# A change to a kernel

A Trainium2 kernel in raw Bass. Each change is traced through the code before it is run; then its result is given, and at the end why.

## The inputs

From the reference program:

~~~python
kernel_name = 'mk_vit_tower_cls_d1_tok_img768_r4_08d37b'
~~~

The reference program's inputs, by name, type and shape:

~~~text
x: float32 [16, 3, 96, 96]
cls_tok: float32 [1, 1, 192]
L0_tok_W: float32 [192, 768]
L0_tok_b: float32 [192]
L0_tok_ln_w: float32 [192]
L0_tok_ln_b: float32 [192]
L0_attn_down_W: float32 [192, 96]
L0_attn_down_b: float32 [96]
L0_attn_up_W: float32 [96, 192]
L0_attn_up_b: float32 [192]
L0_attn_f_in_W: float32 [96, 384]
L0_attn_f_conv_w: float32 [192, 4]
L0_attn_f_conv_b: float32 [192]
L0_attn_f_xproj_W: float32 [192, 56]
L0_attn_f_dt_W: float32 [24, 192]
L0_attn_f_dt_b: float32 [192]
L0_attn_f_A_log: float32 [192, 16]
L0_attn_f_D: float32 [192]
L0_attn_f_out_W: float32 [192, 96]
L0_attn_f_ln_g: float32 [96]
L0_attn_f_ln_b: float32 [96]
L0_attn_b_in_W: float32 [96, 384]
L0_attn_b_conv_w: float32 [192, 4]
L0_attn_b_conv_b: float32 [192]
L0_attn_b_xproj_W: float32 [192, 56]
L0_attn_b_dt_W: float32 [24, 192]
L0_attn_b_dt_b: float32 [192]
L0_attn_b_A_log: float32 [192, 16]
L0_attn_b_D: float32 [192]
L0_attn_b_out_W: float32 [192, 96]
L0_attn_b_ln_g: float32 [96]
L0_attn_b_ln_b: float32 [96]
L0_ffn_Wg: float32 [192, 8]
L0_ffn_W1: float32 [8, 192, 1024]
L0_ffn_W2: float32 [8, 512, 192]
~~~

## The kernel

This version passes the check below. Parts that the changes do not touch are left out, as marked.

~~~python
from contextlib import ExitStack
import numpy as np
import concourse.bass as bass
from concourse import mybir
ALU = mybir.AluOpType
ACT = mybir.ActivationFunctionType
AX = mybir.AxisListType
F32 = mybir.dt.float32
BF16 = mybir.dt.bfloat16
F16 = mybir.dt.float16
U32 = mybir.dt.uint32
P = 128
IMAGES, PATCH, SIDE = 16, 16, 6
SEQ = SIDE * SIDE + 1
N = IMAGES * SEQ
HALF = N // 2
TILES = -(-N // P)
NP_ = TILES * P
D = 192
DK = D // 2
PIX = 3 * PATCH * PATCH
PK = PIX // P
BN = 96
DI = 192
CH = 2 * DI
CC = CH // P
NS, TAPS, R = 16, 4, 24
E, TOP, H = 8, 2, 512
CAP = int(1.2 * N / E)
HC = H // P
KSLOTS = E * CAP
SLOTS = TOP * KSLOTS
EPS = 1e-5
SPLIT = 1024.0
QUADS = NS // 4
SEL = CC * NS
DT_BANK = (2, 0, 4)
B_AHEAD, COPY_AHEAD = 5, 2
FIRST = 0
DROP = 4096.0
C_W, C_B, C_DTB, C_D, C_A = 0, TAPS, TAPS + 1, TAPS + 2, TAPS + 3
CPAR = C_A + NS
R_TB, R_LW, R_UB, R_G = 0, D, 2 * D, 3 * D
RPAR = R_G + 2 * BN
W_DOWN, W_XS, W_Z, W_UP, W_G = 0, 2 * BN, 2 * BN + CH, 2 * BN + 2 * CH, 2 * BN + 2 * CH + D
W96 = W_G + 2 * E
K_PATCH, K_REAL, K_REV, K_BASE = 0, TILES, 2 * TILES, 2 * TILES + E
KCON = K_BASE + E
WARM = [7, 44, 2, 2, 12, 8, 20, 4, 24, 8, 16, 20, 4, 4]
XB, XC, XDT = 0, 2 * NS, 4 * NS
XROWS = XDT + 2 * R
def vit_mamba_moe(nc, a):
    with ExitStack() as ctx:
        def sb(name, shape, dt=F32):
            return ctx.enter_context(nc.sbuf_tensor(name, shape, dt))
        def sem(name):
            return ctx.enter_context(nc.semaphore(name))
        xT = sb("xT", [P, PK, NP_])
        tokW = sb("tokW", [P, PK, D])
        chanp = sb("chanp", [P, CC, CPAR])
        rowp = sb("rowp", [P, RPAR])
        base = sb("base", [P, TILES, D])
        kcon = sb("kcon", [P, KCON])
        col96 = sb("col96", [BN, 3])
        w96 = sb("w96", [BN, W96])
        xpw = sb("xpw", [P, CC, XROWS])
        dtw = sb("dtw", [P, CH])
        outw = sb("outw", [P, CC, BN])
        sel = sb("sel", [3 * 2 * NS, SEL, P], BF16)
        ident = sb("ident", [P, P])
        tri = sb("tri", [P, P], BF16)
        ones = sb("ones", [P, P], BF16)
        iota = sb("iota", [P, KSLOTS], F16)
# ... lines 74 to 92 left out
        mix = sb("mix", [P, 3, CC, N])
        u, dt, du = (mix[:, i] for i in range(3))
        ab, ex, lg = xs, th, xc
        xdt = sb("xdt", [P, N])
        bcr = sb("bcr", [4 * NS, N])
        bparts = sb("bparts", [6 * NS, N], BF16)
        cparts = sb("cparts", [6 * NS, N], BF16)
        negA = sb("negA", [P, CC * NS])
        dA = [sb(f"dA{i}", [P, N]) for i in range(2)]
        Bs = [sb(f"Bs{i}", [P, N]) for i in range(4)]
        dBu = [sb(f"dBu{i}", [P, N])[:] for i in range(2)] + [pix[:, (CC + i) * N:(CC + i + 1) * N] for i in range(2)]
# ... lines 104 to 136 left out
        back = flat[:, 2 * SLOTS:2 * SLOTS + TILES * TOP * D].rearrange("p (t k d) -> p t k d", t=TILES, k=TOP)
        thg = [dA[i][:, 0:4 * CAP].rearrange("p (q s) -> p q s", q=2) for i in range(2)]
        gt = [dBu[i][:, 0:4 * CAP].rearrange("p (q s) -> p q s", q=2) for i in range(2)]
        act_t = [sb(f"act{i}", [P, HC, 2 * CAP]) for i in range(2)]
# ... lines 141 to 143 left out
        ybuf = nc.dram_tensor("ybuf", (SLOTS + 1, D), F32, kind="Internal").ap()
        ps = ctx.enter_context(nc.psum_tensor("ps", [P, 8, 512], F32))
        def halves(b):
            return ps[:, b:b + 2, 0:HALF]
        def split(ap):
            return ap.rearrange("p (s c) -> p s c", s=2)
        def img(ap, lo, hi):
            return ap.rearrange("p (i t) -> p i t", t=SEQ)[:, :, lo:hi]
        s_px = [sem(f"pixels_loaded{k}") for k in range(PK)]
        s_par = sem("token_params_loaded")
# ... lines 154 to 187 left out
        s_hi = sem("high_parts")
        s_r1 = sem("first_rests")
        s_mid = sem("middle_parts")
# ... lines 191 to 195 left out
        s_dt = sem("dt_ready")
# ... lines 197 to 200 left out
        s_nA = sem("negA_ready")
        s_zero = sem("borders_zeroed")
# ... lines 203 to 205 left out
        s_C = [sem(f"C_in_psum{i}") for i in range(2)]
        s_Bs = [sem(f"B_copied{i}") for i in range(4)]
        s_dA = [sem(f"dA_ready{i}") for i in range(2)]
        s_dbu = [sem(f"dBu_ready{i}") for i in range(4)]
        s_scan = [sem(f"scan_done{i}") for i in range(2)]
        s_hc = [sem(f"hC_ready{i}") for i in range(2)]
# ... lines 212 to 252 left out
        def _(sp):
            for k in range(PK):
                sp.dma_start(xT[:, k, :], a["xT"][:, k, :]).then_inc(s_px[k], 16)
            sp.dma_start(base[:], a["base"]).then_inc(s_par, 16)
            sp.dma_start(ident[:], a["ident"]).then_inc(s_id, 16)
            sp.dma_start(xpw[:], a["xpw"]).then_inc(s_xpw, 16)
            sp.dma_start(sel[:], a["sel"]).then_inc(s_sel, 16)
            sp.dma_start(outw[:], a["outw"]).then_inc(s_late, 16)
            sp.dma_start(tri[:], a["tri"]).then_inc(s_route, 16)
            sp.dma_start(ones[:], a["ones"]).then_inc(s_route, 16)
            sp.dma_start(iota[:], a["iota"]).then_inc(s_route, 16)
            for i in range(2):
                sp.dma_start(w1s[i][:], a["W1"][i]).then_inc(s_w1[i], 16)
                sp.dma_start(w2s[i][:], a["W2"][i]).then_inc(s_w2[i], 16)
            sp.wait_ge(s_zr, 1)
            sp.dma_start(ybuf[SLOTS:SLOTS + 1, :], zrow[:]).then_inc(s_zs, 16)
            for i in range(2):
                sp.sem_inc(s_yst[i], 16)
            yv = ybuf[0:SLOTS, :].rearrange("(k e c) d -> e c k d", k=TOP, e=E)
            def load_up(e, slot, done):
                sp.wait_ge(s_hp[1], done)
                sp.dma_start(w1s[slot][:], a["W1"][bass.ds(e, 1)].rearrange("o p k h -> (o p) k h")).then_inc(s_w1[slot], 16)
            def load_down(e, slot):
                sp.dma_start(w2s[slot][:], a["W2"][bass.ds(e, 1)].rearrange("o p k h -> (o p) k h")).then_inc(s_w2[slot], 16)
            def store(e, slot, uses):
                sp.wait_ge(s_yec[slot], uses + 1)
                sp.dma_start(yv[bass.ds(e, 1)].rearrange("o c k d -> (o c) k d"), ye[slot][:]).then_inc(s_yst[slot], 16)
            load_up(2, 0, 1)
            with sp.Fori(0, E // 2 - 2) as j:
                for i in range(2):
                    load_up(j * 2 + (i + 3), 1 - i, j * 2 + (i + 2))
                    store(j * 2 + i, i, j + 1)
                    load_down(j * 2 + (i + 2), i)
            load_up(E - 1, 1, E - 2)
            for i in range(2):
                store(E - 4 + i, i, E // 2 - 1)
                load_down(E - 2 + i, i)
            for i in range(2):
                store(E - 2 + i, i, E // 2)
            for t in range(TILES):
                rows = min(P, N - t * P)
                sp.wait_ge(s_out, t + 1)
                sp.dma_start(a["out"][t * P:t * P + rows, :], back[0:rows, t, 0, :]).then_inc(s_fin, 16)
            sp.wait_ge(s_fin, 16 * TILES)
        @block.gpsimd
        def _(pool):
            nc.gpsimd.memset(dA[0][:], 0.0).then_inc(s_zero, 1)
            nc.gpsimd.memset(dA[1][:], 0.0).then_inc(s_zero, 1)
            nc.gpsimd.memset(g[:, :, N:], 0.0).then_inc(s_zero, 1)
            nc.gpsimd.memset(zrow[:], 0.0).then_inc(s_zr, 1)
            def rstd(n, cols):
                pool.wait_ge(s_var, n)
                nc.gpsimd.tensor_scalar(veps[:, :, 0:cols], mv[:, :, 0:cols, 1], EPS, None, ALU.add).then_inc(s_ve, 1)
                pool.wait_ge(s_ve, n)
                nc.gpsimd.tensor_tensor(rst[:, :, 0:cols], veps[:, :, 0:cols], halfpow[:, :, 0:cols], ALU.pow).then_inc(s_rs, 1)
            nc.gpsimd.memset(halfpow[:], -0.5).then_inc(s_hp5, 1)
            pool.wait_ge(s_hp5, 1)
            rstd(1, 1)
            rstd(2, 1)
            pool.wait_ge(s_rs, 2)
            pool.wait_ge(s_midc, 1)
            nc.gpsimd.tensor_tensor(cparts[4 * NS:6 * NS, :], bcr[XC:XDT, :], cparts[2 * NS:4 * NS, :], ALU.subtract).then_inc(s_loc, 1)
            pool.wait_ge(s_loc, 1)
            def pool_quad(c, q):
                for i in range(4):
                    pool.wait_ge(s_Bs[i], q + (c * QUADS + 1))
                    pool.wait_ge(s_scan[i % 2], q * 2 + (c * 8 + i // 2 + 1))
                    nc.gpsimd.tensor_tensor(dBu[i], du[:, c, :], Bs[i][:], ALU.mult).then_inc(s_dbu[i], 1)
            for i in range(4):
                pool.sem_inc(s_dbu[i], 1)
            for c in range(CC):
                pool.wait_ge(s_du, c + 1)
                if c == 0:
                    with pool.Fori(0, QUADS) as q:
                        pool_quad(c, q)
                else:
                    with pool.Fori(0, QUADS - 1) as q:
                        pool_quad(c, q)
                    if c == 1:
                        pool.wait_ge(s_lg, CC)
                        nc.gpsimd.memset(gR[:, :, N:], 0.0).then_inc(s_zero, 1)
                    pool.wait_ge(s_sz, CC)
                    pool.wait_ge(s_ysb, c)
                    if c == 1:
                        nc.gpsimd.tensor_tensor(g[:, 0, 0:N], ysb, sz[:, 0, :], ALU.mult).then_inc(s_gate, 1)
                    else:
                        nc.gpsimd.tensor_tensor(g[:, 1, 0:N], ysb, sz[:, 1, :], ALU.mult).then_inc(s_gate, 1)
                        nc.gpsimd.tensor_tensor(gR[:, 0, 0:N][:, ::-1], ysb, sz[:, 1, :], ALU.mult).then_inc(s_gate, 1)
                    pool_quad(c, QUADS - 1)
            rstd(3, 2)
            rstd(4, 1)
            pool.wait_ge(s_row, 1)
            pool.wait_ge(s_zs, 16)
            for i in range(2):
                pool.wait_ge(s_yst[i], 16 * (E // 2 + 1))
            for t in range(TILES):
                for k in range(TOP):
                    pool.indirect_dma_start(
                        out=back[:, t, k, :], out_offset=None, in_=ybuf,
                        in_offset=bass.IndirectOffsetOnAxis(ap=rowu[:, t, k:k + 1], axis=0)
                    ).then_inc(s_back[t], 16)
        @block.scalar
        def _(act):
            chain = [0]
            def link(ins):
                chain[0] += 1
                ins.then_inc(s_a, 1)
                act.wait_ge(s_a, chain[0])
# ... lines 361 to 369 left out
            act.wait_ge(s_zt, 3)
            nc.scalar.activation(znT[:, 512:1024], ps[0:DK, 6, :], ACT.Copy).then_inc(s_ztc, 1)
            nc.scalar.activation(znT[:, 1024:1280], ps[0:DK, 7, 0:256], ACT.Copy).then_inc(s_ztc, 1)
            act.wait_ge(s_hf, 1)
            nc.scalar.activation(hR[:], hF[:, ::-1], ACT.Copy).then_inc(s_hr, 1)
            act.wait_ge(s_hw, 1)
            for c in range(CC):
                act.wait_ge(s_xs, c + 1)
                link(nc.scalar.activation(split(xs[:, c, :]), halves(2 * c + 2), ACT.Copy))
                nc.scalar.activation(xc[:, c, :], xs[:, c, :], ACT.Identity, bias=halfw[:, c, TAPS:TAPS + 1],
                                     scale=halfw[:, c, TAPS - 1:TAPS]).then_inc(s_xc0, 1)
            for c in range(CC):
                act.wait_ge(s_xc, c + 1)
                nc.scalar.activation(th[:, c, :], xc[:, c, :], ACT.Tanh).then_inc(s_th, 1)
                act.wait_ge(s_zp, c + 1)
                nc.scalar.activation(split(sz[:, c, :]), halves(2 * c), ACT.Tanh, scale=0.5)
                nc.scalar.activation(split(zs[:, c, :]), halves(2 * c), ACT.Copy, scale=0.5).then_inc(s_zth, 1)
            act.preload_act_table_set("natural_log_exp_and_others")
            nc.scalar.activation(negA[:].rearrange("p (c n) -> p c n", c=CC), chanp[:, :, C_A:C_A + NS], ACT.Exp).then_inc(s_aexp, 1)
            act.wait_ge(s_xp, 1)
            nc.scalar.activation(split(xdt[XDT:XROWS, :]), ps[XDT:XROWS, 6:8, 0:HALF], ACT.Copy).then_inc(s_xdt, 1)
            nc.scalar.activation(split(bparts[2 * NS:4 * NS, :]), ps[XB:XC, 6:8, 0:HALF], ACT.Copy).then_inc(s_hi, 1)
            nc.scalar.activation(split(cparts[0:2 * NS, :]), ps[XC:XDT, 6:8, 0:HALF], ACT.Copy).then_inc(s_hi, 1)
            def log1p_exp(c):
                act.wait_ge(s_ab, c + 1)
                link(nc.scalar.activation(ex[:, c, :], ab[:, c, :], ACT.Exp, scale=-1.0))
                nc.scalar.activation(lg[:, c, :], ex[:, c, :], ACT.Ln, bias=1.0).then_inc(s_lg, 1)
            def copy_b(slot, uses):
                act.wait_ge(s_B[slot], uses)
                nc.scalar.activation(split(Bs[slot][:]), halves(2), ACT.Copy).then_inc(s_Bs[slot], 1)
            for c in range(CC):
                act.wait_ge(s_dtp, c + 1)
                nc.scalar.activation(split(ab[:, c, :]), halves(DT_BANK[c]), ACT.Abs, bias=chanp[:, c, C_DTB:C_DTB + 1]).then_inc(s_ab, 1)
                if c == 0:
                    act.wait_ge(s_r1, 1)
                    nc.scalar.activation(bparts[0:2 * NS, :], bcr[XB:XC, :], ACT.Copy).then_inc(s_mid, 1)
                    log1p_exp(0)
                    copy_b(0, 1)
            copy_b(1, 1)
            log1p_exp(1)
            for n in range(2, COPY_AHEAD):
                copy_b(n, 1)
            act.wait_ge(s_zero, 3)
            act.wait_ge(s_nA, 1)
            def act_quad(c, q, copies=4, between=None):
                for pair in range(2):
                    for i in range(2):
                        n = 2 * pair + i
                        act.wait_ge(s_scan[i], q * 2 + (c * 8 + pair + 2))
                        nc.scalar.activation(img(dA[i][:], 1, SEQ), img(dt[:, c, :], 1, SEQ), ACT.Exp,
                                             scale=negA[:, bass.ds(q * 4 + (c * NS + 2 * pair + i), 1)]).then_inc(s_dA[i], 1)
                        if n < copies:
                            uses = q + (c * QUADS + (n + COPY_AHEAD) // 4 + 1)
                            act.wait_ge(s_dbu[(n + COPY_AHEAD) % 4], uses)
                            copy_b((n + COPY_AHEAD) % 4, uses)
                    if pair == 0 and between:
                        between()
            for c in range(CC):
                act.wait_ge(s_dt, c + 1)
                act_quad(c, 0, between=(lambda: log1p_exp(2)) if c == 0 else None)
                with act.Fori(1, QUADS - (c == CC - 1)) as q:
                    act_quad(c, q)
            act_quad(CC - 1, QUADS - 1, copies=4 - COPY_AHEAD)
            act.preload_act_table_set("exp_and_others")
            act.wait_ge(s_rs, 3)
            act.wait_ge(s_yc, 1)
            for t in range(TILES):
                nc.scalar.activation(yn[:, t, BN:2 * BN], yn[:, t, BN:2 * BN], ACT.Copy, scale=rst[:, t, 1:2]).then_inc(s_yb, 1)
            act.wait_ge(s_yt, 4)
            nc.scalar.activation(yT[:, 0:512], ps[0:BN, 6, :], ACT.Identity, bias=bsum[:, 0:1]).then_inc(s_ytc, 1)
            act.wait_ge(s_yt, TILES)
            nc.scalar.activation(yT[:, 512:640], ps[0:BN, 7, 0:128], ACT.Identity, bias=bsum[:, 0:1]).then_inc(s_ytc, 1)
            act.wait_ge(s_xt, 3)
            nc.scalar.activation(xfT[:, 512:1024], ps[0:DK, 6, :], ACT.Copy).then_inc(s_xtc, 1)
            nc.scalar.activation(xfT[:, 1024:1280], ps[0:DK, 7, 0:256], ACT.Copy).then_inc(s_xtc, 1)
            nc.scalar.activation(xhi[:], zn[:], ACT.Copy, scale=SPLIT).then_inc(s_xh, 1)
            act.wait_ge(s_m, 1)
            nc.scalar.activation(em[:], dm[:], ACT.Exp).then_inc(s_em, 1)
            act.wait_ge(s_xrr, 1)
            nc.scalar.activation(xlo[:], xr[:], ACT.Copy).then_inc(s_xl, 1)
            for q in range(4):
                act.wait_ge(s_g, 2 * q + 1)
                cols = slice(q * SLOTS // 4, (q + 1) * SLOTS // 4)
                nc.scalar.activation(xgT[:, 0, cols], ps[0:DK, 4 + 2 * (q % 2), 0:SLOTS // 4], ACT.Copy,
                                     scale=1.0 / SPLIT).then_inc(s_gc[0], 1)
            for i in range(2):
                act.sem_inc(s_yec[i], 1)
            def gate_tanh(j, i):
                for s in range(2):
                    act.wait_ge(s_hp[s], j * 2 + (i + 1))
                    act.wait_ge(s_hg[s], j * 2 + (i + 1))
                    nc.scalar.activation(thg[s][:], ps[:, 2 * s:2 * s + 2, 2 * CAP:4 * CAP], ACT.Tanh,
                                         scale=0.5).then_inc(s_ht[s], 1)
            def copy_out(j, i):
                act.wait_ge(s_ye[i], j + 2)
                act.wait_ge(s_yst[i], j * 16 + 16)
                nc.scalar.activation(ye[i][:], ps[0:CAP, 4 + i, 0:TOP * D].rearrange("p (k d) -> p k d", k=TOP),
                                     ACT.Copy).then_inc(s_yec[i], 1)
            gate_tanh(0, 0)
            with act.Fori(0, E // 2 - 1) as j:
                gate_tanh(j, 1)
                copy_out(j, 0)
# ... lines 472 to 477 left out
        def _(dve):
            chain = [0]
            V = nc.vector
            V.memset(idle[:], 0.0).then_inc(s_idle, 1)
            def link(ins):
                chain[0] += 1
                ins.then_inc(s_v, 1)
                dve.wait_ge(s_v, chain[0])
            def step(ins):
                chain[0] += 1
                ins.then_inc(s_v, 1)
                return chain[0]
            def settle():
                dve.wait_ge(s_v, chain[0])
            def moments(cols, src, ready):
                for t in range(TILES):
                    ready(t)
                    for d in range(cols):
                        step(V.bn_stats(stats[:, t, d, :], src(t, d)))
                settle()
                for t in range(TILES):
                    for d in range(cols):
                        last = V.bn_aggr(mv[:, t, d, :], stats[:, t, d, :])
                last.then_inc(s_var, 1)
            dve.wait_ge(s_par, 48)
            done = []
            for t in range(TILES):
                dve.wait_ge(s_y, t + 1)
                done.append(step(V.scalar_tensor_tensor(h0[:, t, :], rowp[:, R_TB:R_TB + D], kcon[:, K_PATCH + t:K_PATCH + t + 1],
                                                        ps[:, t, 0:D], ALU.mult, ALU.add)))
            moments(1, lambda t, d: h0[:, t, :], lambda t: dve.wait_ge(s_v, done[t]))
            dve.wait_ge(s_var, 1)
            for t in range(TILES):
# ... lines 511 to 513 left out
            done = [step(V.scalar_tensor_tensor(h0[:, t, :], h0[:, t, :], rst[:, t, 0:1], base[:, t, :], ALU.mult, ALU.add))
                    for t in range(TILES)]
            moments(1, lambda t, d: h0[:, t, :], lambda t: dve.wait_ge(s_v, done[t]))
            dve.wait_ge(s_var, 2)
            dve.wait_ge(s_rs, 2)
# ... lines 519 to 521 left out
            dve.wait_ge(s_zn, TILES)
            step(V.tensor_tensor(h0[:], h0[:], rowp[:, None, R_UB:R_UB + D].broadcast_to([P, TILES, D]), ALU.add))
            dve.wait_ge(s_zt, 1)
            V.tensor_copy(znT[:, 0:512], ps[0:DK, 5, :]).then_inc(s_ztc, 1)
            dve.wait_ge(s_chp, 16)
            V.tensor_scalar(halfw[:], chanp[:, :, 0:TAPS + 1], 0.5, None, ALU.mult).then_inc(s_hw, 1)
            dve.wait_ge(s_w96, 32)
            step(V.tensor_tensor(bsum[:], col96[:, 1:2], col96[:, 2:3], ALU.add))
            dve.wait_ge(s_h, 1)
            V.tensor_scalar(split(hF[:]), ps[0:BN, 0:2, 0:HALF], col96[:, 0:1], None, ALU.add).then_inc(s_hf, 1)
            dve.wait_ge(s_hw, 1)
            def silu_u(c):
                dve.wait_ge(s_th, c + 1)
                V.scalar_tensor_tensor(u[:, c, :], th[:, c, :], 1.0, xc[:, c, :], ALU.add, ALU.mult).then_inc(s_u, 1)
            done = [0] * CC
            for c, k in ((0, 1), (0, 2), (1, 1), (0, 3), (1, 2), (2, 1), (1, 3), (2, 2), (2, 3)):
                if k == 1:
                    dve.wait_ge(s_xc0, c + 1)
                else:
                    dve.wait_ge(s_v, done[c])
                o = img(xc[:, c, :], k, SEQ)
                ins = V.scalar_tensor_tensor(o, img(xs[:, c, :], 0, SEQ - k), halfw[:, c, TAPS - 1 - k:TAPS - k], o,
                                             ALU.mult, ALU.add)
                if k < TAPS - 1:
                    done[c] = step(ins)
                else:
                    ins.then_inc(s_xc, 1)
            for c in range(CC):
                silu_u(c)
            for c in range(CC):
                dve.wait_ge(s_zth, c + 1)
                V.scalar_tensor_tensor(sz[:, c, :], sz[:, c, :], 1.0, zs[:, c, :], ALU.add, ALU.mult).then_inc(s_sz, 1)
            dve.wait_ge(s_hi, 1)
            V.tensor_tensor(split(bcr[XB:XC, :]), ps[XB:XC, 6:8, 0:HALF], split(bparts[2 * NS:4 * NS, :]), ALU.subtract).then_inc(s_r1, 1)
            dve.wait_ge(s_hi, 2)
            V.tensor_tensor(split(bcr[XC:XDT, :]), ps[XC:XDT, 6:8, 0:HALF], split(cparts[0:2 * NS, :]), ALU.subtract).then_inc(s_r1, 1)
            dve.wait_ge(s_aexp, 1)
            V.tensor_scalar(negA[:], negA[:], -1.0, None, ALU.mult).then_inc(s_nA, 1)
            dve.wait_ge(s_r1, 2)
            V.tensor_copy(cparts[2 * NS:4 * NS, :], bcr[XC:XDT, :]).then_inc(s_midc, 1)
            def step_size(c):
                dve.wait_ge(s_relu, c + 1)
                dve.wait_ge(s_lg, c + 1)
                V.tensor_tensor(dt[:, c, :], dt[:, c, :], lg[:, c, :], ALU.add).then_inc(s_dt, 1)
                dve.wait_ge(s_dt, c + 1)
                V.tensor_tensor(du[:, c, :], dt[:, c, :], u[:, c, :], ALU.mult).then_inc(s_du, 1)
            for c in range(CC):
                dve.wait_ge(s_ab, c + 1)
                V.tensor_scalar(split(dt[:, c, :]), halves(DT_BANK[c]), chanp[:, c, C_DTB:C_DTB + 1], 0.0, ALU.add, ALU.max).then_inc(s_relu, 1)
                if c == 0:
                    dve.wait_ge(s_mid, 1)
                    V.tensor_tensor(bparts[4 * NS:6 * NS, :], bcr[XB:XC, :], bparts[0:2 * NS, :], ALU.subtract).then_inc(s_lo, 1)
                    step_size(0)
            dve.wait_ge(s_zero, 3)
            for i in range(2):
                dve.sem_inc(s_scan[i], 2)
                dve.sem_inc(s_hc[i], 1)
            def sum_out(c):
                for i in range(2):
                    dve.wait_ge(s_acc[i], 8 * (c + 1) + 1)
                if c > 0:
                    dve.wait_ge(s_gate, 2 * c - 1)
                V.scalar_tensor_tensor(split(ysb), split(u[:, c, :]), chanp[:, c, C_D:C_D + 1], halves(0),
                                       ALU.mult, ALU.add).then_inc(s_ysb, 1)
            def dve_quad(c, q):
                for pair in range(2):
                    uses = q * 2 + (c * 8 + pair)
                    for i in range(2):
                        dve.wait_ge(s_dA[i], uses + 1)
                        dve.wait_ge(s_dbu[2 * pair + i], q + (c * QUADS + 2))
                        dve.wait_ge(s_hc[i], uses + 1)
                        V.tensor_tensor_scan(hs[i][:], dA[i][:], dBu[2 * pair + i], 0.0, ALU.mult, ALU.add).then_inc(s_scan[i], 1)
                    if q is FIRST and c == 0:
                        step_size(pair + 1)
                    if pair == 0 and q is FIRST and c > 0:
                        sum_out(c - 1)
                    for i in range(2):
                        dve.wait_ge(s_C[i], uses + 1)
                        dve.wait_ge(s_acc[i], uses + 1)
                        dve.wait_ge(s_scan[i], uses + 3)
                        V.tensor_tensor(split(hc[i][:]), split(hs[i][:]), halves(4 + 2 * i), ALU.mult).then_inc(s_hc[i], 1)
            for c in range(CC):
                dve_quad(c, FIRST)
                with dve.Fori(1, QUADS) as q:
                    dve_quad(c, q)
            dve.wait_ge(s_sz, CC)
            dve.wait_ge(s_zero, 4)
            sum_out(CC - 1)
            dve.wait_ge(s_ysb, CC)
            V.tensor_tensor(gR[:, 1, 0:N][:, ::-1], ysb, sz[:, 2, :], ALU.mult).then_inc(s_gr, 1)
            o_of = lambda t, d: ps[:, t // 2 * 2 + d, (t % 2) * BN:(t % 2 + 1) * BN]
            moments(2, o_of, lambda t: dve.wait_ge(s_o, min(t // 2 * 2 + 2, TILES)))
            dve.wait_ge(s_var, 3)
            for d in (1, 0):
                for t in range(TILES):
                    ins = V.scalar_tensor_tensor(yn[:, t, d * BN:(d + 1) * BN], o_of(t, d), mv[:, t, d, 0:1],
                                                 rowp[:, R_G + d * BN:R_G + (d + 1) * BN], ALU.subtract, ALU.mult)
                    if d == 0 or t < TILES - 1:
                        step(ins)
                    else:
                        ins.then_inc(s_yc, 1)
            settle()
            dve.wait_ge(s_rs, 3)
            for t in range(TILES):
                dve.wait_ge(s_yb, t + 1)
                V.scalar_tensor_tensor(yn[:, t, 0:BN], yn[:, t, 0:BN], rst[:, t, 0:1], yn[:, t, BN:2 * BN],
                                       ALU.mult, ALU.add).then_inc(s_yn, 1)
            done = []
            for t in range(TILES):
                dve.wait_ge(s_up, min(t // 2 * 2 + 2, TILES))
                done.append(step(V.tensor_tensor(h0[:, t, :], h0[:, t, :], ps[:, t // 2, (t % 2) * D:(t % 2 + 1) * D], ALU.add)))
            moments(1, lambda t, d: h0[:, t, :], lambda t: dve.wait_ge(s_v, done[t]))
            dve.wait_ge(s_var, 4)
            dve.wait_ge(s_rs, 4)
# ... lines 636 to 641 left out
            V.scalar_tensor_tensor(xr[:], zn[:], SPLIT, xhi[:], ALU.mult, ALU.subtract).then_inc(s_xrr, 1)
            rev = kcon[:, None, K_REV:K_REV + E].broadcast_to([P, TILES, E])
            real = kcon[:, K_REAL:K_REAL + TILES].rearrange("p (t o) -> p t o", o=1).broadcast_to([P, TILES, E])
            dve.wait_ge(s_lgp, 1)
# ... lines 646 to 660 left out
            dve.wait_ge(s_em, 1)
            link(V.tensor_scalar(wts[:, 1, :], em[:], 1.0, None, ALU.add))
            link(V.reciprocal(wts[:, 0, :], wts[:, 1, :]))
            step(V.tensor_tensor(wts[:, 1, :], em[:], wts[:, 0, :], ALU.mult))
# ... lines 665 to 667 left out
            for k in range(TOP):
                link(V.tensor_tensor(psel[:, :, k, :], ohm[:, k], kcon[:, None, K_BASE:K_BASE + E].broadcast_to([P, TILES, E]), ALU.mult))
            link(V.tensor_reduce(eb[:], psel[:], AX.X, ALU.add))
            link(V.scalar_tensor_tensor(slot[:], pos[:], -1.0, eb[:], ALU.add, ALU.add))
# ... lines 672 to 674 left out
            for k in range(TOP):
                for t in range(TILES):
                    V.tensor_scalar(disp[:, t, k * KSLOTS:(k + 1) * KSLOTS], iota[:], slot[:, t, k:k + 1], None,
                                    ALU.is_equal).then_inc(s_disp, 1)
            link(V.tensor_scalar(row[:], slot[:], 0.0, None, ALU.max))
            link(V.tensor_scalar(row[:, :, 1], row[:, :, 1], float(KSLOTS), None, ALU.add))
            link(V.tensor_scalar(row[:], row[:], float(SLOTS), None, ALU.min))
            V.tensor_copy(rowu[:], row[:]).then_inc(s_row, 1)
            for q in range(4):
                dve.wait_ge(s_g, 2 * q + 2)
                cols = slice(q * SLOTS // 4, (q + 1) * SLOTS // 4)
                V.tensor_scalar(xgT[:, 1, cols], ps[0:DK, 5 + 2 * (q % 2), 0:SLOTS // 4], 1.0 / SPLIT, None,
                                ALU.mult).then_inc(s_gc[1], 1)
            for i in range(2):
                dve.sem_inc(s_hg[i], 1)
                dve.sem_inc(s_act[i], 1)
            with dve.Fori(0, E // 2) as j:
                for i in range(2):
                    for s in range(2):
                        dve.wait_ge(s_ht[s], j * 2 + i + 1)
                        V.scalar_tensor_tensor(gt[s][:], thg[s][:], 1.0, ps[:, 2 * s:2 * s + 2, 2 * CAP:4 * CAP],
                                               ALU.add, ALU.mult).then_inc(s_hg[s], 1)
                        dve.wait_ge(s_hg[s], j * 2 + i + 2)
                        dve.wait_ge(s_ye[i], j + 1)
                        V.scalar_tensor_tensor(act_t[i][:, 2 * s:2 * s + 2, :], gt[s][:], 0.5,
                                               ps[:, 2 * s:2 * s + 2, 0:2 * CAP], ALU.mult, ALU.mult).then_inc(s_act[s], 1)
            for t in range(TILES):
                dve.wait_ge(s_back[t], 16 * TOP)
                link(V.scalar_tensor_tensor(h0[:, t, :], back[:, t, 0, :], wts[:, 0, t:t + 1], h0[:, t, :], ALU.mult, ALU.add))
                V.scalar_tensor_tensor(back[:, t, 0, :], back[:, t, 1, :], wts[:, 1, t:t + 1], h0[:, t, :],
                                       ALU.mult, ALU.add).then_inc(s_out, 1)
        @block.tensor
        def _(pe):
            mm = nc.tensor.matmul
            def keep_warm(count, bank):
                with pe.Fori(0, -(-count // 4)) as _:
                    for _ in range(min(count, 4)):
                        mm(ps[:, bank, :], idle[:, 0:P], idle[:], start=True, stop=True)
            pe.wait_ge(s_idle, 1)
            keep_warm(WARM[0], 7)
            for k in range(PK):
                pe.wait_ge(s_px[k], 32)
                for t in range(TILES):
                    last = mm(ps[:, t, 0:D], xT[:, k, t * P:(t + 1) * P], tokW[:, k, :], start=k == 0, stop=k == PK - 1)
                    if k == PK - 1:
                        last.then_inc(s_y, 1)
            def transpose_rows(ready, done):
                for q in range(2 * TILES):
                    k, t = divmod(q, TILES)
                    pe.wait_ge(ready, t + 1 if k == 0 else TILES)
                    last = nc.tensor.transpose(ps[0:DK, 5 + q // 4, (q % 4) * P:(q % 4 + 1) * P],
                                               zn[:, t, k * DK:(k + 1) * DK], ident[:])
                    if q % 4 == 3 or q == 2 * TILES - 1:
                        last.then_inc(done, 1)
            pe.wait_ge(s_id, 16)
            keep_warm(WARM[1], 7)
            transpose_rows(s_zn, s_zt)
            keep_warm(WARM[2], 4)
            pe.wait_ge(s_w96, 32)
            pe.wait_ge(s_ztc, 3)
# ... lines 735 to 740 left out
            def in_proj(col, bank, c, done):
                for lo, hi, src in parts[c]:
                    for h in range(2):
                        last = mm(ps[lo:hi, bank + h, 0:HALF], w96[:, col + c * P + lo:col + c * P + hi],
                                  src[:, h * HALF:(h + 1) * HALF], start=True, stop=True)
                last.then_inc(done, 1)
            keep_warm(WARM[3], 4)
            pe.wait_ge(s_hf, 1)
            in_proj(W_XS, 2, 0, s_xs)
# ... lines 750 to 756 left out
            pe.wait_ge(s_xpw, 16)
            pe.wait_ge(s_xc0, 3)
            keep_warm(WARM[4], 6)
            for c in range(CC):
                pe.wait_ge(s_u, c + 1)
                for h in range(2):
                    last = mm(ps[0:XROWS, 6 + h, 0:HALF], xpw[:, c, :], u[:, c, h * HALF:(h + 1) * HALF],
                              start=c == 0, stop=c == CC - 1)
            last.then_inc(s_xp, 1)
            pe.wait_ge(s_zth, 2)
            keep_warm(WARM[5], 2)
            pe.wait_ge(s_dtw, 16)
            pe.wait_ge(s_xdt, 1)
            for c in range(CC):
                pe.wait_ge(s_zth, max(DT_BANK[c] // 2, c - 1) + 1)
                for h in range(2):
                    last = mm(ps[:, DT_BANK[c] + h, 0:HALF], dtw[XDT:XROWS, c * P:(c + 1) * P],
                              xdt[XDT:XROWS, h * HALF:(h + 1) * HALF], start=True, stop=True)
                last.then_inc(s_dtp, 1)
            def bcast(bank, parts, idx, done):
                for h in range(2):
                    last = mm(ps[:, bank + h, 0:HALF], sel[:, idx, :].rearrange("p o m -> p (o m)"),
                              parts[:, h * HALF:(h + 1) * HALF], start=True, stop=True)
                last.then_inc(done, 1)
            pe.wait_ge(s_sel, 16)
            pe.wait_ge(s_lo, 1)
            pe.wait_ge(s_relu, 1)
            bcast(2, bparts, slice(0, 1), s_B[0])
            for k in range(1, B_AHEAD):
                pe.wait_ge(s_Bs[(k - 1) % 4], (k - 1) // 4 + 1)
                bcast(2, bparts, slice(k, k + 1), s_B[k % 4])
                if k == 1:
                    pe.wait_ge(s_loc, 1)
                    pe.wait_ge(s_relu, CC)
                if k < 3:
                    bcast(2 + 2 * k, cparts, slice(k - 1, k), s_C[k - 1])
                if k == 2:
                    keep_warm(WARM[13], 0)
            for i in range(2):
                pe.sem_inc(s_acc[i], 1)
            def pe_quad(c, q, more_b=4, more_c=4):
                for i in range(4):
                    pe.wait_ge(s_hc[i % 2], q * 2 + (c * 8 + i // 2 + 2))
                    for h in range(2):
                        last = mm(ps[:, h, 0:HALF], ident[:], hc[i % 2][:, h * HALF:(h + 1) * HALF],
                                  start=q is FIRST and i == 0, stop=False, skip_group_check=True)
                    last.then_inc(s_acc[i % 2], 1)
                    if i < more_c:
                        bcast(4 + 2 * (i % 2), cparts, bass.ds(q * 4 + (c * NS + i + 2), 1), s_C[i % 2])
                    if i < more_b:
                        pe.wait_ge(s_Bs[(i + B_AHEAD - 1) % 4], q + (c * QUADS + (i + B_AHEAD - 1) // 4 + 1))
                        bcast(2, bparts, bass.ds(q * 4 + (c * NS + i + B_AHEAD), 1), s_B[(i + B_AHEAD) % 4])
            for c in range(CC):
                if c > 0:
                    pe.wait_ge(s_ysb, c)
                pe_quad(c, FIRST)
                with pe.Fori(1, QUADS - 2 * (c == CC - 1)) as q:
                    pe_quad(c, q)
            pe_quad(CC - 1, QUADS - 2, more_b=8 - B_AHEAD)
            pe_quad(CC - 1, QUADS - 1, more_b=0, more_c=2)
            keep_warm(WARM[12], 2)
            pe.wait_ge(s_late, 16)
            pe.wait_ge(s_gate, 3)
            pe.wait_ge(s_zero, 4)
            pe.wait_ge(s_gr, 1)
            for t in range(TILES):
                rows = slice(t * P, (t + 1) * P)
                of, ob = (ps[:, t // 2 * 2 + d, (t % 2) * BN:(t % 2 + 1) * BN] for d in range(2))
                mm(of, g[:, 0, rows], outw[:, 0, :], start=True, stop=False)
                mm(of, g[0:64, 1, rows], outw[0:64, 1, :], start=False, stop=True)
                mm(ob, gR[:, 1, rows], outw[:, 2, :], start=True, stop=False)
                mm(ob, gR[64:P, 0, rows], outw[64:P, 1, :], start=False, stop=True).then_inc(s_o, 1)
            keep_warm(WARM[6], 6)
            for t in range(TILES):
                pe.wait_ge(s_yn, t + 1)
                nc.tensor.transpose(ps[0:BN, 6 + t // 4, (t % 4) * P:(t % 4 + 1) * P], yn[:, t, 0:BN],
                                    ident[:]).then_inc(s_yt, 1)
            keep_warm(WARM[7], 5)
            pe.wait_ge(s_ytc, 2)
            for t in range(TILES):
                mm(ps[:, t // 2, (t % 2) * D:(t % 2 + 1) * D], yT[:, t * P:(t + 1) * P], w96[:, W_UP:W_UP + D],
                   start=True, stop=True).then_inc(s_up, 1)
            keep_warm(WARM[8], 5)
            transpose_rows(s_x2, s_xt)
            keep_warm(WARM[9], 3)
            pe.wait_ge(s_xtc, 3)
            for t in range(TILES):
# ... lines 844 to 846 left out
            last.then_inc(s_lgp, 1)
            keep_warm(WARM[10], 3)
            pe.wait_ge(s_route, 48)
            pe.wait_ge(s_oh, 1)
            for t in range(TILES):
                for b in range(t + 1):
                    last = mm(ps[:, 5, t * TOP * E:(t + 1) * TOP * E], tri[:] if b == t else ones[:],
                              ohb[:, b].rearrange("p k e -> p (k e)"), start=b == 0, stop=b == t)
            last.then_inc(s_pos, 1)
            keep_warm(WARM[11], 3)
            pe.wait_ge(s_xl, 1)
            for q in range(4):
                pe.wait_ge(s_disp, TILES if q < 2 else TILES * TOP)
                if q == 0:
                    pe.wait_ge(s_row, 1)
# ... lines 862 to 873 left out
            for i in range(2):
                pe.sem_inc(s_ye[i], 1)
            def up(j, i):
                pe.wait_ge(s_w1[i], j * 16 + 16)
                for s in range(2):
                    pe.wait_ge(s_act[s], j * 2 + (i + 1))
                    for q in range(2 * s, 2 * s + 2):
                        for half in range(2):
                            for k in range(2):
                                src = xgT[:, k, :].rearrange("p (k e c) -> p e k c", k=TOP, e=E)[:, bass.ds(j * 2 + i, 1)]
                                col = half * H + q * P
                                last = mm(ps[:, q, half * 2 * CAP:(half + 1) * 2 * CAP].rearrange("p (k c) -> p k c", k=TOP),
# ... lines 886 to 888 left out
            def down(j, i):
                pe.wait_ge(s_w2[i], j * 16 + 16)
                pe.wait_ge(s_yec[i], j + 1)
                for s in range(2):
                    pe.wait_ge(s_act[s], j * 2 + (i + 2))
                for k in range(TOP):
                    for q in range(HC):
                        last = mm(ps[0:CAP, 4 + i, k * D:(k + 1) * D], act_t[i][:, q, k * CAP:(k + 1) * CAP],
                                  w2s[i][:, q, :], start=q == 0, stop=q == HC - 1)
                last.then_inc(s_ye[i], 1)
            up(0, 0)
            with pe.Fori(0, E // 2 - 1) as j:
                up(j, 1)
                down(j, 0)
# ... lines 903 to 907 left out
def kernel(**inputs):
    import concourse.bacc as bacc
    import ml_dtypes
    from concourse.bass_utils import run_bass_kernel_spmd
    I = {k: np.asarray(v) for k, v in inputs.items()}
    f32 = np.float32
    def both(name):
        v = np.concatenate([I["L0_attn_f_" + name], I["L0_attn_b_" + name]], axis=0)
        return v.reshape((CC, P) + v.shape[1:]).swapaxes(0, 1)
    x = I["x"].reshape(IMAGES, 3, SIDE, PATCH, SIDE, PATCH).transpose(1, 3, 5, 0, 2, 4).reshape(PIX, IMAGES, SEQ - 1)
    xT = np.zeros((PIX, NP_), f32)
# ... lines 919 to 927 left out
    def rows96(w):
        return w.reshape(2, DK, -1).transpose(1, 0, 2).reshape(DK, -1)
# ... lines 930 to 947 left out
    kcon = np.concatenate([((tok < N) & (tok % SEQ > 0)), tok < N, np.tile(E - np.arange(E), (P, 1)),
                           np.tile(CAP * np.arange(E), (P, 1))], axis=1).astype(f32)
    at = np.arange(P)
    arrays = {
# ... lines 952 to 961 left out
        "iota": np.tile(np.arange(KSLOTS), (P, 1)).astype(np.float16),
# ... lines 963 to 967 left out
    aps = {k: nc.dram_tensor(k + "_dram", v.shape, mybir.dt.from_np(v.dtype), kind="ExternalInput").ap()
           for k, v in arrays.items()}
    aps["out"] = nc.dram_tensor("out_dram", (N, D), F32, kind="ExternalOutput").ap()
# ... lines 971 to 974 left out
~~~

## The check

Each version is built for the chip and then run in the instruction-level simulator with its race detector on. The run must end, and the outputs must be finite and agree with the reference within bounds. A version can fail by a data race, a semaphore race, a deadlock, NaN or inf, wrong values, a read of memory that it has not written, or a refusal by the build. The simulator fills memory that was never written with NaN and refuses most reads of bytes that still belong to an earlier tile.

## Change 1, to the kernel above

~~~diff
--- before.py
+++ after.py
@@ -35,7 +35,7 @@
 QUADS = NS // 4
 SEL = CC * NS
 DT_BANK = (2, 0, 4)
-B_AHEAD, COPY_AHEAD = 5, 2
+B_AHEAD, COPY_AHEAD = 6, 3
 FIRST = 0
 DROP = 4096.0
 C_W, C_B, C_DTB, C_D, C_A = 0, TAPS, TAPS + 1, TAPS + 2, TAPS + 3
@@ -46,7 +46,7 @@
 W96 = W_G + 2 * E
 K_PATCH, K_REAL, K_REV, K_BASE = 0, TILES, 2 * TILES, 2 * TILES + E
 KCON = K_BASE + E
-WARM = [7, 44, 2, 2, 12, 8, 20, 4, 24, 8, 16, 20, 4, 4]
+WARM = [7, 44, 2, 2, 12, 8, 20, 4, 24, 8, 16, 20, 4, 2, 2, 0, 4, 4, 4]
 XB, XC, XDT = 0, 2 * NS, 4 * NS
 XROWS = XDT + 2 * R
 def vit_mamba_moe(nc, a):
@@ -397,36 +397,43 @@
             def copy_b(slot, uses):
                 act.wait_ge(s_B[slot], uses)
                 nc.scalar.activation(split(Bs[slot][:]), halves(2), ACT.Copy).then_inc(s_Bs[slot], 1)
-            for c in range(CC):
+            def step_size_abs(c):
                 act.wait_ge(s_dtp, c + 1)
                 nc.scalar.activation(split(ab[:, c, :]), halves(DT_BANK[c]), ACT.Abs, bias=chanp[:, c, C_DTB:C_DTB + 1]).then_inc(s_ab, 1)
-                if c == 0:
-                    act.wait_ge(s_r1, 1)
-                    nc.scalar.activation(bparts[0:2 * NS, :], bcr[XB:XC, :], ACT.Copy).then_inc(s_mid, 1)
-                    log1p_exp(0)
-                    copy_b(0, 1)
+            def decay(c, q, n):
+                i = n % 2
+                act.wait_ge(s_scan[i], q * 2 + (c * 8 + n // 2 + 2))
+                nc.scalar.activation(img(dA[i][:], 1, SEQ), img(dt[:, c, :], 1, SEQ), ACT.Exp,
+                                     scale=negA[:, bass.ds(q * 4 + (c * NS + n), 1)]).then_inc(s_dA[i], 1)
+            def next_b(c, q, n):
+                uses = q + (c * QUADS + (n + COPY_AHEAD) // 4 + 1)
+                act.wait_ge(s_dbu[(n + COPY_AHEAD) % 4], uses)
+                copy_b((n + COPY_AHEAD) % 4, uses)
+            def act_quad(c, q, first=0, copies=4):
+                for n in range(first, 4):
+                    decay(c, q, n)
+                    if n < copies:
+                        next_b(c, q, n)
+            step_size_abs(0)
+            act.wait_ge(s_r1, 1)
+            nc.scalar.activation(bparts[0:2 * NS, :], bcr[XB:XC, :], ACT.Copy).then_inc(s_mid, 1)
+            log1p_exp(0)
+            copy_b(0, 1)
+            act.wait_ge(s_zero, 3)
+            act.wait_ge(s_nA, 1)
+            act.wait_ge(s_dt, 1)
+            decay(0, 0, 0)
             copy_b(1, 1)
-            log1p_exp(1)
+            step_size_abs(1)
+            step_size_abs(2)
             for n in range(2, COPY_AHEAD):
                 copy_b(n, 1)
-            act.wait_ge(s_zero, 3)
-            act.wait_ge(s_nA, 1)
-            def act_quad(c, q, copies=4, between=None):
-                for pair in range(2):
-                    for i in range(2):
-                        n = 2 * pair + i
-                        act.wait_ge(s_scan[i], q * 2 + (c * 8 + pair + 2))
-                        nc.scalar.activation(img(dA[i][:], 1, SEQ), img(dt[:, c, :], 1, SEQ), ACT.Exp,
-                                             scale=negA[:, bass.ds(q * 4 + (c * NS + 2 * pair + i), 1)]).then_inc(s_dA[i], 1)
-                        if n < copies:
-                            uses = q + (c * QUADS + (n + COPY_AHEAD) // 4 + 1)
-                            act.wait_ge(s_dbu[(n + COPY_AHEAD) % 4], uses)
-                            copy_b((n + COPY_AHEAD) % 4, uses)
-                    if pair == 0 and between:
-                        between()
+            next_b(0, 0, 0)
             for c in range(CC):
                 act.wait_ge(s_dt, c + 1)
-                act_quad(c, 0, between=(lambda: log1p_exp(2)) if c == 0 else None)
+                act_quad(c, 0, first=c == 0)
+                if c < CC - 1:
+                    log1p_exp(c + 1)
                 with act.Fori(1, QUADS - (c == CC - 1)) as q:
                     act_quad(c, q)
             act_quad(CC - 1, QUADS - 1, copies=4 - COPY_AHEAD)
@@ -565,6 +572,9 @@
                 V.tensor_tensor(dt[:, c, :], dt[:, c, :], lg[:, c, :], ALU.add).then_inc(s_dt, 1)
                 dve.wait_ge(s_dt, c + 1)
                 V.tensor_tensor(du[:, c, :], dt[:, c, :], u[:, c, :], ALU.mult).then_inc(s_du, 1)
+            for i in range(2):
+                dve.sem_inc(s_scan[i], 2)
+                dve.sem_inc(s_hc[i], 1)
             for c in range(CC):
                 dve.wait_ge(s_ab, c + 1)
                 V.tensor_scalar(split(dt[:, c, :]), halves(DT_BANK[c]), chanp[:, c, C_DTB:C_DTB + 1], 0.0, ALU.add, ALU.max).then_inc(s_relu, 1)
@@ -573,9 +583,6 @@
                     V.tensor_tensor(bparts[4 * NS:6 * NS, :], bcr[XB:XC, :], bparts[0:2 * NS, :], ALU.subtract).then_inc(s_lo, 1)
                     step_size(0)
             dve.wait_ge(s_zero, 3)
-            for i in range(2):
-                dve.sem_inc(s_scan[i], 2)
-                dve.sem_inc(s_hc[i], 1)
             def sum_out(c):
                 for i in range(2):
                     dve.wait_ge(s_acc[i], 8 * (c + 1) + 1)
@@ -591,8 +598,6 @@
                         dve.wait_ge(s_dbu[2 * pair + i], q + (c * QUADS + 2))
                         dve.wait_ge(s_hc[i], uses + 1)
                         V.tensor_tensor_scan(hs[i][:], dA[i][:], dBu[2 * pair + i], 0.0, ALU.mult, ALU.add).then_inc(s_scan[i], 1)
-                    if q is FIRST and c == 0:
-                        step_size(pair + 1)
                     if pair == 0 and q is FIRST and c > 0:
                         sum_out(c - 1)
                     for i in range(2):
@@ -602,8 +607,11 @@
                         V.tensor_tensor(split(hc[i][:]), split(hs[i][:]), halves(4 + 2 * i), ALU.mult).then_inc(s_hc[i], 1)
             for c in range(CC):
                 dve_quad(c, FIRST)
-                with dve.Fori(1, QUADS) as q:
+                with dve.Fori(1, QUADS - 1) as q:
                     dve_quad(c, q)
+                if c < CC - 1:
+                    step_size(c + 1)
+                dve_quad(c, QUADS - 1)
             dve.wait_ge(s_sz, CC)
             dve.wait_ge(s_zero, 4)
             sum_out(CC - 1)
@@ -707,6 +715,8 @@
         def _(pe):
             mm = nc.tensor.matmul
             def keep_warm(count, bank):
+                if count == 0:
+                    return
                 with pe.Fori(0, -(-count // 4)) as _:
                     for _ in range(min(count, 4)):
                         mm(ps[:, bank, :], idle[:, 0:P], idle[:], start=True, stop=True)
@@ -778,20 +788,22 @@
                     last = mm(ps[:, bank + h, 0:HALF], sel[:, idx, :].rearrange("p o m -> p (o m)"),
                               parts[:, h * HALF:(h + 1) * HALF], start=True, stop=True)
                 last.then_inc(done, 1)
+            pe.wait_ge(s_hi, 2)
+            pe.wait_ge(s_r1, 2)
+            keep_warm(WARM[13], 7)
             pe.wait_ge(s_sel, 16)
             pe.wait_ge(s_lo, 1)
             pe.wait_ge(s_relu, 1)
             bcast(2, bparts, slice(0, 1), s_B[0])
             for k in range(1, B_AHEAD):
+                keep_warm(WARM[13 + k], 7 if k < 3 else 0)
                 pe.wait_ge(s_Bs[(k - 1) % 4], (k - 1) // 4 + 1)
                 bcast(2, bparts, slice(k, k + 1), s_B[k % 4])
-                if k == 1:
+                if k == 2:
                     pe.wait_ge(s_loc, 1)
                     pe.wait_ge(s_relu, CC)
-                if k < 3:
-                    bcast(2 + 2 * k, cparts, slice(k - 1, k), s_C[k - 1])
-                if k == 2:
-                    keep_warm(WARM[13], 0)
+                    for i in range(2):
+                        bcast(4 + 2 * i, cparts, slice(i, i + 1), s_C[i])
             for i in range(2):
                 pe.sem_inc(s_acc[i], 1)
             def pe_quad(c, q, more_b=4, more_c=4):
~~~

### Trace

1. Hunks in order.
 a. `B_AHEAD, COPY_AHEAD = 6, 3`: B broadcasts (PSUM banks 2-3, s_B/s_Bs) and B copies (Bs slots, s_dbu) each run one item further ahead.
 b. WARM grows to 19 entries; indices 13..18 are 2, 2, 0, 4, 4, 4.
 c. ACT: new helpers; `decay(0, 0, 0)` comes early, the Abs for c=1,2 later, log1p_exp(1) and (2) after quad 0 of c=0 and c=1.
 d. DVE: the s_scan/s_hc initial increments move above the relu loop.
 e. DVE: step_size(1) and (2) move from quad 0 of c=0 to before the last quad of c=0 and c=1.
 f. PE: keep_warm returns on 0; new waits on s_hi and s_r1; warm-up in banks 7 and 0; C broadcasts both at k==2.

2. WARM. `keep_warm(WARM[13], 7)` gives 2 matmuls. In the loop, k=1 uses WARM[14]=2 in bank 7, k=2 uses WARM[15]=0 and returns, and k=3,4,5 use WARM[16..18]=4 in bank 0. The highest index is 18 and the length is 19. `keep_warm(WARM[12], 2)` still reads 4.

3. Does bank 7 still hold the x projection when it is overwritten? Its readers are the ACT xdt copy, the ACT bparts and cparts copies, and the two DVE subtractions. PE has already waited `s_xdt, 1`, and now waits `s_hi, 2` and `s_r1, 2`. These are increments on the reading instructions themselves, so all five reads are complete. The skill page on PSUM names same bank × quadrant overlap of two engines as a collision; no ACT or DVE access to banks 6-7 follows until C is broadcast there. Closed by `pe.wait_ge(s_r1, 2)`.

4. Bank 0 holds dt for c=1 (DT_BANK[1]=0). It is read by Abs in step_size_abs(1) and by the DVE relu. The first warm-up in bank 0 is at k=3, after `pe.wait_ge(s_relu, CC)` at k==2; relu c=1 itself waits s_ab 2, so the Abs read is finished too. Accumulation later opens bank 0 with start=True at FIRST, i==0, so the leftover values are replaced. C goes to banks 4-5, whose dt for c=2 is covered by the same s_relu 3, and to 6-7, covered by step 3. C reads cparts after s_loc, as before.

5. PE prologue against ACT, looking for a cycle.
 k=0 needs s_lo and s_relu 1, which come from ACT step_size_abs(0), the bparts copy and DVE.
 k=1 needs s_Bs[0]=1, from copy_b(0,1), which is before ACT's `s_dt, 1` wait.
 DVE step_size(0) needs s_lg 1 from log1p_exp(0), already issued, and gives s_dt 1. ACT's s_zero 3 and s_nA come from Pool and DVE with no dependence on the PE prologue.
 decay(0,0,0) needs s_scan[0] >= 2.

6. Who supplies that 2? In the old place the increments followed the relu loop, and relu c=1 waits s_ab 2, which ACT now issues after decay. That would close a cycle. The hunk moves `dve.sem_inc(s_scan[i], 2)` above the loop, so decay proceeds. copy_b(1,1) takes B1, then Abs 1 and 2 run, DVE reaches s_relu 3, and PE passes k==2. PE issues B2 before that wait, so copy_b(2,1) is served. No cycle.

7. Earlier increments: what did they protect? DVE scans still follow `dve.wait_ge(s_zero, 3)`, and ACT has its own s_zero 3 wait before decay, so the dA border memsets are ordered before Exp writes. Pool's first multiplies are now gated by s_du 1 and s_Bs only; they write dBu, of which [2] and [3] lie in pix columns from CC*N. The pix definition is left out; xs could lie in the preceding CC*N columns without overlap, but that cannot be read. Every s_scan increment still comes from DVE in one order, so no second source meets a wait.

8. Prologue end. next_b(0,0,0): slot 3, uses 0+3//4+1=1, s_dbu[3] >= 1 from Pool's initial increment; copies B3. PE k=4 waits s_Bs[3] 1. PE k=5 waits s_Bs[0] 2, the copy of B4, made by next_b(0,0,1) after decay(0,0,1). That needs s_scan[1] 2 (initial) and s_dbu[0] 2, Pool's first product, needing s_du 1 and Bs[0]. None needs s_acc, which PE raises after the prologue. Then PE raises s_acc and DVE's first hc can run.

9. Middle trip. At item m, PE waits for B(m+5) copied, then broadcasts B(m+6). ACT copies B(m+5) after decay m+2, which needs scan m; PE has passed hc of m, so scan m is done. The slot's former tenant B(m+1) must be multiplied: that product needs its copy and an older scan. B(m+5) itself was broadcast at item m-1. Numbers: c=0, q=2, i=3 (m=11): `s_Bs[0] >= 2+2+1=5`, the fifth use of slot 0, B16, from next_b(0,3,1), uses 3+1+1=5 and s_dbu[0] >= 5 = 1+4 products. It agrees.

10. Chunk boundary. step_size(1) precedes DVE quad (0,3) and waits s_lg 2, from log1p_exp(1) after ACT quad (0,0), whose decay 3 needs s_scan[1] 3, the first scan of slot 1. That is met before. ACT's `s_dt, 2` wait and Pool's `s_du, 2` are then satisfied before item 16. PE item 15 waits for B20, copied after decay 17, which needs scan 15 and product 16; both are available. Then PE waits s_ysb 1; sum_out(0) needs s_acc 9 on both, already given, and DVE reaches it after scans 16 and 17. For c=2, step_size(2) waits s_lg 3, from log1p_exp(2) after ACT quad (1,0). No hang.

11. Tail. ACT c=2: q=2, n=3 copies B46; the last quad with copies=1 copies B47. PE (2,2) with more_b=2 broadcasts 46 and 47. The counts end together at 48.

12. Operands. `first=c == 0` gives range(True, 4), items 1..3. DVE's `q is FIRST` is false for the split-off q=3, so sum_out is not repeated. `bass.ds(0*4+..., 1)` was already used with an integer q. All sel indices up to 47 are inside SEL=48.

13. Delayed lifetimes. ex, lg, ab alias th, xc, xs; lg is now live for c=2 until step_size(2) late in chunk 1. Is a buffer reused earlier? Pool does `pool.wait_ge(s_lg, CC)` before the gR memset, so ACT's reads of ab and ex are ordered. DVE's read `lg[:, 2, :]` in step_size(2) is not ordered by that: Pool after its third c=1 quad has only waited s_scan[1] >= 14, twelve scans, through q=1 of c=1. If gR lay in xc, a race would result; gR's and ysb's definitions are in left-out lines. A wait on s_lg fits a gR laid over th or xs, where Ln's end frees the bytes, rather than over xc, where s_dt would be the natural guard. No printed line shows a conflict. ysb, written at sum_out(0), is likewise unseen.

14. dt and du for c=1,2: relu writes dt early, the add follows s_relu and s_lg, and du follows s_dt. ACT reads dt[:, c] after s_dt c+1, and Pool reads du after s_du c+1. These are guarded exactly as printed.

15. Forecast. The printed handshakes close, including the moved s_scan increment and both warm-up banks. The riskiest new access is the late read of lg[:, 2] beside the gR memset, for which the nearest printed guard is `pool.wait_ge(s_lg, CC)`; the aliasing is unseen, so a data race remains the main alternative. A pass is expected.

Verdict before the run: it passes the check (chance of passing: 74 in 100).

### Result

The version passed the check.

## Why change 1 passed

A near version failed with a data race:

~~~text
PsumBankConflict: PSUM bank conflict (core 0): PE WRITE(ps) and the earlier Activation READ(ps) both use PSUM bank 6, partitions 0-31, and nothing orders them: the earlier instruction is Activation instruction #33 and engine PE is only synchronized with Activation instructions through #32.
Prior Instruction I-387 : ACT Activation out=[dt.bfloat16@bparts_set+18944:[[592, 32], [1, 592]]] in=[dt.float32@ps_set+3072:[[4096, 32], [512, 2], [1, 296]], 0, 1, 0] func=ActivationFunctionType.Copy  update:S[high_parts]++1
[cut]
~~~

From that version to this one:

~~~diff
--- before.py
+++ after.py
@@ -573,4 +573,7 @@
                 dve.wait_ge(s_dt, c + 1)
                 V.tensor_tensor(du[:, c, :], dt[:, c, :], u[:, c, :], ALU.mult).then_inc(s_du, 1)
+            for i in range(2):
+                dve.sem_inc(s_scan[i], 2)
+                dve.sem_inc(s_hc[i], 1)
             for c in range(CC):
                 dve.wait_ge(s_ab, c + 1)
@@ -581,7 +584,4 @@
                     step_size(0)
             dve.wait_ge(s_zero, 3)
-            for i in range(2):
-                dve.sem_inc(s_scan[i], 2)
-                dve.sem_inc(s_hc[i], 1)
             def sum_out(c):
                 for i in range(2):
@@ -789,5 +789,7 @@
                               parts[:, h * HALF:(h + 1) * HALF], start=True, stop=True)
                 last.then_inc(done, 1)
-            keep_warm(WARM[13], 6)
+            pe.wait_ge(s_hi, 2)
+            pe.wait_ge(s_r1, 2)
+            keep_warm(WARM[13], 7)
             pe.wait_ge(s_sel, 16)
             pe.wait_ge(s_lo, 1)
@@ -795,5 +797,5 @@
             bcast(2, bparts, slice(0, 1), s_B[0])
             for k in range(1, B_AHEAD):
-                keep_warm(WARM[13 + k], 0)
+                keep_warm(WARM[13 + k], 7 if k < 3 else 0)
                 pe.wait_ge(s_Bs[(k - 1) % 4], (k - 1) // 4 + 1)
                 bcast(2, bparts, slice(k, k + 1), s_B[k % 4])
~~~

The place nearest to breaking is the new warm-up in PSUM banks that still hold the x projection. Banks 6-7 are read by ACT's `split(xdt[XDT:XROWS, :])` copy, by its bparts and cparts copies (`s_hi`), and by the two DVE subtractions (`s_r1`). PE had waited only `s_xdt, 1`, which the copy just before the bparts copy raises. In the near version `keep_warm(WARM[13], 6)` wrote bank 6 with no further wait. The message names exactly that: PE synchronized through Activation #32, the bparts copy being #33, both on bank 6, partitions 0-31.

This version puts `pe.wait_ge(s_hi, 2)` and `pe.wait_ge(s_r1, 2)` before `keep_warm(WARM[13], 7)`. Each increment sits on a reading instruction, so all readers have finished. The rule is the PSUM skill page's: two engines on one bank and quadrant must be ordered by semaphore; the message applies it.

Two other near-version differences are not named in the message. `keep_warm(WARM[13 + k], 0)` at k=1 would write bank 0 before `pe.wait_ge(s_relu, CC)`, while c=1's dt may be there; here k<3 uses bank 7. The late `dve.sem_inc(s_scan[i], 2)` would likely deadlock: ACT's `decay(0, 0, 0)` waits for it, while DVE's relu for c=1 waits for the Abs behind that decay. Neither outcome is shown by a run.

On a chip. No chip run of this version is shown, and a pass in the simulator leaves that open.

The trace in hindsight. Step 3 decided it, with steps 4 and 6 closing the bank 0 and s_scan risks. Step 13's "has only waited s_scan[1] >= 14, twelve scans, through q=1 of c=1" is right: the memset follows Pool's q=0..2, whose last wait is 2*2+(8+1+1)=14; with the initial 2 that is twelve scans of slot 1, so through pair 1 of q=1 in c=1, and the order against `lg[:, 2, :]` stays unproved there. Steps 7 and 13 rested on left-out lines (pix, gR, ysb); the pass shows no reported conflict over gR or ysb, without showing the layout.

To carry over. When warm-up matmuls are moved into a PSUM bank, list every ACT and DVE read or write of that bank and check that PE waits on an increment carried by each, by a later compute instruction or drain of the same engine, or by an instruction issued behind a wait for it, directly or through a chain of such waits; when a wait moves earlier on one engine, check that its initial increment does not sit behind work that engine still owes.
